# Four-slot edge buffers and a software-pipelined edge-network loop on the tensor engine

A Trainium2 kernel in raw Bass, reviewed for correctness before it was run.

## The reference

~~~python
import numpy as np
import jax
import jax.numpy as jnp
def _softmax(x, axis=-1):
    return jax.nn.softmax(x, axis=axis)
def _gelu(x):
    return jax.nn.gelu(x, approximate=True)
def _silu(x):
    return jax.nn.silu(x)
def _sigmoid(x):
    return jax.nn.sigmoid(x)
def _layernorm(x, axis=-1, eps=1e-05):
    m = jnp.mean(x, axis=axis, keepdims=True)
    v = jnp.var(x, axis=axis, keepdims=True)
    return (x - m) / jnp.sqrt(v + eps)
def _scatter_add(tgt, idx, src, axis=0):
    return tgt.at[idx].add(src)
def _segment_sum(src, seg, n):
    return jax.ops.segment_sum(src, seg, n)
kernel_name = 'mk_gnn_preln_d2_gnn_r8_678772'
def setup_inputs(seed: int=0):
    np.random.seed(seed)
    _w = jnp.asarray
    def _rec_inputs():
        import jax
        import jax.numpy as jnp
        _gk = jax.random.key(seed)
        x = -0.0001006 + 1 * jax.random.normal(jax.random.fold_in(_gk, 1), (6250, 96), jnp.float32)
        src = jax.random.randint(jax.random.fold_in(_gk, 2), (200000,), 0, 6250, jnp.int32)
        dst = jnp.minimum((6250 * jax.random.uniform(jax.random.fold_in(_gk, 3), (200000,)) ** 2.0).astype(jnp.int32), 49999)
        _o = jnp.argsort(dst, stable=True)
        src = src[_o]
        dst = dst[_o]
        edge_attr_17 = jax.random.uniform(jax.random.fold_in(_gk, 11), (200000, 17), jnp.float32, 0.0, 1)
        return (x, src, dst, edge_attr_17)
    x, src, dst, edge_attr_17 = _rec_inputs()
    def _L0_gnn_setup():
        import jax, jax.numpy as jnp
        import numpy as np
        N = 6250
        E = 100000
        D = 96
        ED = 17
        key = jax.random.key(seed)
        ks = jax.random.split(key, 12)
        x = jax.random.normal(ks[0], (N, D), dtype=jnp.float32)
        edge_index = jax.random.randint(ks[1], (2, E), 0, N, dtype=jnp.int64)
        edge_attr = jax.random.uniform(ks[2], (E, ED), dtype=jnp.float32)
        s = 1.0 / np.sqrt(ED)
        W1 = jax.random.uniform(ks[3], (D, ED), jnp.float32, -s, s)
        b1 = jax.random.uniform(ks[4], (D,), jnp.float32, -s, s)
        s = 1.0 / np.sqrt(D)
        W2 = jax.random.uniform(ks[5], (D, D), jnp.float32, -s, s)
        b2 = jax.random.uniform(ks[6], (D,), jnp.float32, -s, s)
        Ws = jax.random.uniform(ks[7], (D, D), jnp.float32, -s, s)
        bs = jax.random.uniform(ks[8], (D,), jnp.float32, -s, s)
        Wn = jax.random.uniform(ks[9], (D, D), jnp.float32, -s, s)
        bn = jax.random.uniform(ks[10], (D,), jnp.float32, -s, s)
        return {'x': x, 'edge_index': edge_index, 'edge_attr': edge_attr, 'W1': W1, 'b1': b1, 'W2': W2, 'b2': b2, 'Ws': Ws, 'bs': bs, 'Wn': Wn, 'bn': bn}
    _L0_gnn_all = _L0_gnn_setup()
    _L0_gnn_in = {k: v for k, v in _L0_gnn_all.items() if k in ('W1', 'b1', 'W2', 'b2', 'Ws', 'bs', 'Wn', 'bn')}
    del _L0_gnn_all
    def _L1_gnn_setup():
        import jax, jax.numpy as jnp
        import numpy as np
        N_NODES = 6250
        N_EDGES = 100000
        D_IN = 96
        D_OUT = 96
        key = jax.random.key(seed)
        k1, k2, k3, k4 = jax.random.split(key, 4)
        x = jax.random.normal(k1, (N_NODES, D_IN), dtype=jnp.float32)
        edge_index = jax.random.randint(k2, (2, N_EDGES), 0, N_NODES, dtype=jnp.int64)
        W = jax.random.normal(k3, (D_IN, D_OUT), dtype=jnp.float32) * (1.0 / np.sqrt(D_IN))
        b = jax.random.normal(k4, (D_OUT,), dtype=jnp.float32) * 0.01
        return {'x': x, 'edge_index': edge_index, 'W': W, 'b': b}
    _L1_gnn_all = _L1_gnn_setup()
    _L1_gnn_in = {k: v for k, v in _L1_gnn_all.items() if k in ('W', 'b')}
    del _L1_gnn_all
    return {'x': x, 'src': src, 'dst': dst, 'edge_attr_17': edge_attr_17, 'L0_gnn_W1': _L0_gnn_in['W1'], 'L0_gnn_b1': _L0_gnn_in['b1'], 'L0_gnn_W2': _L0_gnn_in['W2'], 'L0_gnn_b2': _L0_gnn_in['b2'], 'L0_gnn_Ws': _L0_gnn_in['Ws'], 'L0_gnn_bs': _L0_gnn_in['bs'], 'L0_gnn_Wn': _L0_gnn_in['Wn'], 'L0_gnn_bn': _L0_gnn_in['bn'], 'L1_gnn_W': _L1_gnn_in['W'], 'L1_gnn_b': _L1_gnn_in['b']}
def reference(x, src, dst, edge_attr_17, L0_gnn_W1, L0_gnn_b1, L0_gnn_W2, L0_gnn_b2, L0_gnn_Ws, L0_gnn_bs, L0_gnn_Wn, L0_gnn_bn, L1_gnn_W, L1_gnn_b):
    import jax
    import jax.numpy as jnp
    def _L0_gnn_ref(x, edge_index, edge_attr, W1, b1, W2, b2, Ws, bs, Wn, bn):
        import jax, jax.numpy as jnp
        import numpy as np
        N = 6250
        E = 100000
        D = 96
        ED = 17
        src, dst = (edge_index[0], edge_index[1])
        h = jax.nn.relu(edge_attr @ W1.T + b1)
        w = h @ W2.T + b2
        msg = w * x[src]
        agg = jax.ops.segment_sum(msg, dst, num_segments=x.shape[0])
        return jax.nn.relu(x @ Ws.T + bs + agg @ Wn.T + bn)
    def _L1_gnn_ref(x, edge_index, W, b):
        import jax, jax.numpy as jnp
        import numpy as np
        N_NODES = 6250
        N_EDGES = 100000
        D_IN = 96
        D_OUT = 96
        num_nodes = x.shape[0]
        src, dst = (edge_index[0], edge_index[1])
        messages = x[src] @ W + b
        out = jax.ops.segment_sum(messages, dst, num_segments=num_nodes)
        deg = jax.ops.segment_sum(jnp.ones((dst.shape[0],), dtype=x.dtype), dst, num_segments=num_nodes)
        deg = jnp.clip(deg, 1.0, None)
        return out / deg[:, None]
    edge_index = jnp.stack([src, dst])
    h = jnp.maximum(_layernorm(x, axis=-1), 0.0)
    x = x + _L0_gnn_ref(h, edge_index, edge_attr_17, L0_gnn_W1, L0_gnn_b1, L0_gnn_W2, L0_gnn_b2, L0_gnn_Ws, L0_gnn_bs, L0_gnn_Wn, L0_gnn_bn)
    h = jnp.maximum(_layernorm(x, axis=-1), 0.0)
    x = x + _L1_gnn_ref(h, edge_index, L1_gnn_W, L1_gnn_b)
    return x
_drawn_inputs = setup_inputs
def setup_inputs(seed=0):
    import zlib
    import numpy as np
    out = dict(_drawn_inputs(seed))
    spreads = {}
    factors = {'L1_gnn_b': 8.0}
    for name, (base, spread) in spreads.items():
        noise = np.random.default_rng([zlib.crc32(name.encode()), seed]).standard_normal(out[name].shape)
        drawn = base * np.exp(spread * noise) if base else spread * noise
        out[name] = jnp.asarray(drawn.astype(out[name].dtype))
    for name, factor in factors.items():
        out[name] = (out[name] * factor).astype(out[name].dtype)
    return out
~~~

## The kernel before

This version passed the check below.

~~~python
from contextlib import ExitStack
import concourse.bass as bass
from concourse import mybir
F32 = mybir.dt.float32
I32 = mybir.dt.int32
ALU = mybir.AluOpType
ACT = mybir.ActivationFunctionType
AX = mybir.AxisListType
P = 128
N = 6250
E = 200000
D = 96
DE = 17
D1 = D + 1
TILES = -(-N // P)
LAST = N - (TILES - 1) * P
NPAD = TILES * P
J = 8
GE = J * P
GROUPS = -(-E // GE)
EPAD = GROUPS * GE
STEPS = GROUPS // 2
Q = 7
TURNS = TILES // Q
HALF = 512
BP = 98
EPS = 1e-5
assert GROUPS % 2 == 0 and TILES % Q == 0 and GROUPS % BP == 0
def gnn_program(nc, x, src_ids, dst_ids, dst_flat, edge_attr, w1t, b1, w2t, b2, wst, bs, wnt, bn, w, b, out):
    table = [nc.dram_tensor(f"node_table{n}", (NPAD, D1), F32, kind="Internal").ap() for n in range(2)]
    bounds_dram = nc.dram_tensor("bounds_dram", (GROUPS, 2), I32, kind="Internal").ap()
    with ExitStack() as ctx:
        def sb(name, shape, dt=F32):
            return ctx.enter_context(nc.sbuf_tensor(name, shape, dt))
        def sem(name):
            return ctx.enter_context(nc.semaphore(name))
        x_sb = sb("x_sb", [P, TILES, D])
        xc = sb("xc", [P, TILES, D])
        h_sb = sb("h_sb", [P, TILES, D1])
        acc = sb("acc", [P, TILES, D1])
        stat = sb("stat", [P, 4, TILES])
        dst_i = sb("dst_i", [P, GROUPS * J], I32)
        dst_f = sb("dst_f", [P, GROUPS * J])
        dst_b = sb("dst_b", [BP, GROUPS // BP, GE], I32)
        bnd = sb("bnd", [BP, GROUPS // BP, 2], I32)
        bounds = sb("bounds", [1, GROUPS * 2], I32)
        node_no = sb("node_no", [P, NPAD])
        ident = sb("ident", [P, P])
        idx = [sb(f"idx{s}", [P, J], I32) for s in range(2)]
        gat = [sb(f"gat{s}", [P, J, D1]) for s in range(2)]
        ea = [sb(f"ea{s}", [DE, GE]) for s in range(2)]
        hid = sb("hid", [D1, GE])
        msg = sb("msg", [P, J, D])
        onehot = sb("onehot", [P, J, P])
        stage_h = sb("stage_h", [P, Q, D1])
        stage_a = sb("stage_a", [P, Q, D1])
        ht = sb("ht", [D1, Q, P])
        at = sb("at", [D1, Q, P])
        w1t_sb = sb("w1t_sb", [DE, D])
        b1_sb = sb("b1_sb", [D, 1])
        w2t_sb = sb("w2t_sb", [D1, D])
        wst_sb = sb("wst_sb", [D1, D])
        wnt_sb = sb("wnt_sb", [D1, D])
        w_sb = sb("w_sb", [D1, D])
        hid_ps = ctx.enter_context(nc.psum_tensor("hid_ps", [P, 2 * HALF], F32))
        w_ps = ctx.enter_context(nc.psum_tensor("w_ps", [P, J, P], F32))
        agg_ps = ctx.enter_context(nc.psum_tensor("agg_ps", [P, HALF], F32))
        node_ps = ctx.enter_context(nc.psum_tensor("node_ps", [P, J, P], F32))
        ht_ps = hid_ps[:, :].rearrange("p (q n) -> p q n", n=P)
        at_ps = w_ps
        x_zeroed = sem("x_zeroed")
        x_in = sem("x_in")
        dst_in = sem("dst_in")
        dstb_in = sem("dstb_in")
        weights_in = sem("weights_in")
        bounds_out = sem("bounds_out")
        bounds_in = sem("bounds_in")
        pool_consts = sem("pool_consts")
        bounds_ready = sem("bounds_ready")
        ones_ready = sem("ones_ready")
        dve_done = sem("dve_done")
        var_ready = sem("var_ready")
        std_ready = sem("std_ready")
        h_ready = sem("h_ready")
        table_out = sem("table_out")
        idx_in = [sem(f"idx_in{s}") for s in range(2)]
        ea_in = [sem(f"ea_in{s}") for s in range(2)]
        gat_in = [sem(f"gat_in{s}") for s in range(2)]
        gat_free = [sem(f"gat_free{s}") for s in range(2)]
        hid_done = sem("hid_done")
        relu_done = sem("relu_done")
        w_done = sem("w_done")
        msg_done = sem("msg_done")
        onehot_done = sem("onehot_done")
        agg_done = sem("agg_done")
        acc_added = sem("acc_added")
        layer_done = sem("layer_done")
        stage_done = sem("stage_done")
        trans_done = sem("trans_done")
        copied = sem("copied")
        node_done = sem("node_done")
        node_used = sem("node_used")
        out_ready = sem("out_ready")
        out_written = sem("out_written")
        block = ctx.enter_context(nc.Block())
        def nodes(t):
            return t.rearrange("(t p) d -> p t d", p=P)
        @block.sync
        def _(sp):
            sp.wait_ge(x_zeroed, 1)
            sp.dma_start(x_sb[:, 0:TILES - 1, :], nodes(x[0:(TILES - 1) * P, :])).then_inc(x_in, 16)
            sp.dma_start(x_sb[0:LAST, TILES - 1, :], x[(TILES - 1) * P:N, :]).then_inc(x_in, 16)
            sp.dma_start(dst_b[:, :, :], dst_flat.rearrange("(p q e) -> p q e", p=BP, e=GE)).then_inc(dstb_in, 16)
            sp.dma_start(dst_i[:, :], dst_ids).then_inc(dst_in, 16)
            for tile, array in ((w1t_sb[:, :], w1t), (b1_sb[:, :], b1), (w2t_sb[0:D, :], w2t), (w2t_sb[D:D1, :], b2),
                                (wst_sb[0:D, :], wst), (wst_sb[D:D1, :], bs), (wnt_sb[0:D, :], wnt),
                                (wnt_sb[D:D1, :], bn), (w_sb[0:D, :], w), (w_sb[D:D1, :], b)):
                sp.dma_start(tile, array).then_inc(weights_in, 16)
            sp.wait_ge(bounds_ready, 1)
            sp.dma_start(bounds_dram.rearrange("(p q) c -> p q c", p=BP), bnd[:, :, :]).then_inc(bounds_out, 16)
            sp.wait_ge(bounds_out, 16)
            sp.dma_start(bounds[:, :], bounds_dram.rearrange("g c -> (g c)").rearrange("(a n) -> a n", a=1)).then_inc(bounds_in, 16)
            for layer in range(2):
                sp.wait_ge(h_ready, layer + 1)
                sp.dma_start(nodes(table[layer]), h_sb[:, :, :]).then_inc(table_out, 16)
                with sp.Fori(0, STEPS) as it:
                    for s in range(2):
                        g = it * 2 + s
                        if layer == 0:
                            sp.wait_ge(hid_done, g * 2 + 2)
                            sp.dma_start(ea[s][:, :], edge_attr[bass.ds(g, 1), :, :].rearrange("g c e -> (g c) e")).then_inc(ea_in[s], 16)
                        sp.wait_ge(gat_free[s], it + (layer * STEPS + 1))
                        sp.dma_start(idx[s][:, :], src_ids[bass.ds(g, 1), :, :].rearrange("g p j -> (g p) j")).then_inc(idx_in[s], 16)
            sp.wait_ge(out_ready, 1)
            sp.dma_start(nodes(out[0:(TILES - 1) * P, :]), xc[:, 0:TILES - 1, :]).then_inc(out_written, 16)
            sp.dma_start(out[(TILES - 1) * P:N, :], xc[0:LAST, TILES - 1, :]).then_inc(out_written, 16)
            sp.wait_ge(out_written, 32)
        @block.gpsimd
        def _(pool):
            pool.iota(node_no[:, :], [[1, NPAD]], base=0, channel_multiplier=0,
                      allow_small_or_imprecise_dtypes=True).then_inc(pool_consts, 1)
            pool.memset(ident[:, :], 0.0).then_inc(pool_consts, 1)
            pool.wait_ge(pool_consts, 2)
            pool.affine_select(out=ident[:, :], in_=ident[:, :], compare_op=ALU.not_equal, fill=1.0, base=0,
                               pattern=[[-1, P]], channel_multiplier=1).then_inc(pool_consts, 1)
            for s in range(2):
                pool.sem_inc(gat_free[s], 1)
            for layer in range(2):
                pool.wait_ge(table_out, 16 * (layer + 1))
                with pool.Fori(0, STEPS) as it:
                    for s in range(2):
                        pool.wait_ge(gat_free[s], it + (layer * STEPS + 1))
                        pool.nop(nofuse=True)
                        pool.wait_ge(idx_in[s], it * 16 + (16 * layer * STEPS + 16))
                        pool.nop(nofuse=True)
                        for j in range(J):
                            pool.indirect_dma_start(gat[s][:, j, :], None, table[layer],
                                                    bass.IndirectOffsetOnAxis(ap=idx[s][:, j:j + 1], axis=0)).then_inc(gat_in[s], 16)
        @block.scalar
        def _(act):
            act.sem_inc(relu_done, 2)
            def root(n):
                act.wait_ge(var_ready, n + 1)
                nc.scalar.activation(stat[:, 2, :], stat[:, 1, :], ACT.Sqrt).then_inc(std_ready, 1)
            def to_sbuf(turns_before, both):
                with act.Fori(0, TURNS) as it:
                    act.wait_ge(trans_done, it + (turns_before + 1))
                    act.wait_ge(node_done, it + (turns_before + 1))
                    if both:
                        nc.scalar.activation(ht[:, :, :], ht_ps[0:D1, 0:Q, :], ACT.Copy)
                    nc.scalar.activation(at[:, :, :], at_ps[0:D1, 0:Q, :], ACT.Copy).then_inc(copied, 1)
            root(0)
            act.wait_ge(weights_in, 160)
            act.wait_ge(ones_ready, 1)
            with act.Fori(0, GROUPS) as g:
                for half in range(2):
                    act.wait_ge(hid_done, g * 2 + (half + 5))
                    if half == 0:
                        act.wait_ge(w_done, g + 1)
                    cols = slice(half * HALF, (half + 1) * HALF)
                    nc.scalar.activation(hid[0:D, cols], hid_ps[0:D, cols], ACT.Relu, bias=b1_sb[:, :]).then_inc(relu_done, 1)
            to_sbuf(0, True)
            root(1)
            to_sbuf(TURNS, False)
        @block.tensor
        def _(pe):
            pe.sem_inc(hid_done, 4)
            pe.sem_inc(w_done, 1)
            pe.sem_inc(node_done, 1)
            pe.wait_ge(weights_in, 160)
            pe.wait_ge(pool_consts, 3)
            pe.wait_ge(bounds_in, 16)
            pairs = pe.alloc_register("pe_pairs")
            pe.reg_mov(pairs, 0)
            def aggregate(layer, g, rhs, width):
                first = pe.value_load(bounds[0:1, bass.ds(g * 2, 1)], min_val=0, max_val=TILES - 1)
                end = pe.value_load(bounds[0:1, bass.ds(g * 2 + 1, 1)], min_val=1, max_val=TILES)
                with pe.Fori(first, end) as blk:
                    n = pe.snap(pairs)
                    pe.wait_ge(onehot_done, n + 1)
                    pe.wait_ge(acc_added, n + 1)
                    for j in range(J):
                        last = nc.tensor.matmul(agg_ps[:, 0:width], onehot[:, j, :], rhs[:, j, :], start=(j == 0), stop=(j == J - 1))
                    last.then_inc(agg_done, 1)
                    pe.reg_add(pairs, pairs, 1)
            with pe.Fori(0, STEPS) as it:
                for s in range(2):
                    g = it * 2 + s
                    pe.wait_ge(ea_in[s], it * 16 + 16)
                    for half in range(2):
                        pe.wait_ge(relu_done, g * 2 + (half + 1))
                        cols = slice(half * HALF, (half + 1) * HALF)
                        last = nc.tensor.matmul(hid_ps[0:D, cols], w1t_sb[:, :], ea[s][:, cols], start=True, stop=True)
                        last.then_inc(hid_done, 1)
                    pe.wait_ge(msg_done, g + 1)
                    for half in range(2):
                        pe.wait_ge(relu_done, g * 2 + (half + 3))
                        for j in range(half * J // 2, (half + 1) * J // 2):
                            last = nc.tensor.matmul(w_ps[:, j, 0:D], hid[:, j * P:(j + 1) * P], w2t_sb[:, :], start=True, stop=True)
                    last.then_inc(w_done, 1)
                    pe.wait_ge(msg_done, g + 2)
                    aggregate(0, g, msg, D)
            with pe.Fori(0, TURNS) as it:
                pe.wait_ge(stage_done, it + 1)
                for q in range(Q):
                    nc.tensor.transpose(ht_ps[0:D1, q, :], stage_h[:, q, :], ident[:, :])
                    last = nc.tensor.transpose(at_ps[0:D1, q, :], stage_a[:, q, :], ident[:, :])
                last.then_inc(trans_done, 1)
                pe.wait_ge(copied, it + 1)
                pe.wait_ge(node_used, it + 1)
                for q in range(Q):
                    nc.tensor.matmul(node_ps[:, q, 0:D], ht[:, q, :], wst_sb[:, :], start=True, stop=False)
                    last = nc.tensor.matmul(node_ps[:, q, 0:D], at[0:D, q, :], wnt_sb[0:D, :], start=False, stop=True)
                last.then_inc(node_done, 1)
            with pe.Fori(0, STEPS) as it:
                for s in range(2):
                    g = it * 2 + s
                    pe.wait_ge(gat_in[s], it * (16 * J) + (16 * J * (STEPS + 1)))
                    aggregate(1, g, gat[s], D1)
            with pe.Fori(0, TURNS) as it:
                pe.wait_ge(stage_done, it + (TURNS + 1))
                for q in range(Q):
                    last = nc.tensor.transpose(at_ps[0:D1, q, :], stage_a[:, q, :], ident[:, :])
                last.then_inc(trans_done, 1)
                pe.wait_ge(copied, it + (TURNS + 1))
                pe.wait_ge(node_used, it + (TURNS + 1))
                for q in range(Q):
                    last = nc.tensor.matmul(node_ps[:, q, 0:D], at[:, q, :], w_sb[:, :], start=True, stop=True)
                last.then_inc(node_done, 1)
        @block.vector
        def _(dve):
            steps = [0]
            def step(ins):
                steps[0] += 1
                ins.then_inc(dve_done, 1)
                dve.wait_ge(dve_done, steps[0])
            def bcast(a):
                return a.unsqueeze(2).to_broadcast([P, TILES, D])
            def layernorm(n):
                step(nc.vector.reduce_sum(stat[:, 0, :], x_sb[:, :, :], axis=AX.X))
                step(nc.vector.tensor_single_scalar(stat[:, 0, :], stat[:, 0, :], 1.0 / D, ALU.mult))
                step(nc.vector.tensor_tensor(xc[:, :, :], x_sb[:, :, :], bcast(stat[:, 0, :]), ALU.subtract))
                step(nc.vector.tensor_tensor(h_sb[:, :, 0:D], xc[:, :, :], xc[:, :, :], ALU.mult))
                step(nc.vector.reduce_sum(stat[:, 1, :], h_sb[:, :, 0:D], axis=AX.X))
                nc.vector.tensor_scalar(stat[:, 1, :], stat[:, 1, :], 1.0 / D, EPS, ALU.mult, ALU.add).then_inc(var_ready, 1)
                dve.wait_ge(std_ready, n + 1)
                step(nc.vector.reciprocal(stat[:, 3, :], stat[:, 2, :]))
                nc.vector.scalar_tensor_tensor(h_sb[:, :, 0:D], xc[:, :, :], 0.0, bcast(stat[:, 3, :]), ALU.max, ALU.mult).then_inc(h_ready, 1)
            def aggregate(g, pairs, width):
                first = dve.value_load(bounds[0:1, bass.ds(g * 2, 1)], min_val=0, max_val=TILES - 1)
                end = dve.value_load(bounds[0:1, bass.ds(g * 2 + 1, 1)], min_val=1, max_val=TILES)
                ids = dst_f[:, bass.ds(g * J, J)].unsqueeze(2).to_broadcast([P, J, P])
                with dve.Fori(first, end) as blk:
                    n = dve.snap(pairs)
                    nos = node_no[:, bass.ds(blk * P, P)].unsqueeze(1).to_broadcast([P, J, P])
                    nc.vector.tensor_tensor(onehot[:, :, :], nos, ids, ALU.is_equal).then_inc(onehot_done, 1)
                    dve.wait_ge(acc_added, n + 1)
                    dve.wait_ge(agg_done, n + 1)
                    acc_blk = acc[:, bass.ds(blk, 1), 0:width].rearrange("p a d -> p (a d)")
                    nc.vector.tensor_tensor(acc_blk, acc_blk, agg_ps[:, 0:width], ALU.add).then_inc(acc_added, 1)
                    dve.reg_add(pairs, pairs, 1)
            nc.vector.memset(x_sb[:, TILES - 1, :], 0.0).then_inc(x_zeroed, 1)
            nc.vector.memset(hid[D:D1, :], 1.0).then_inc(ones_ready, 1)
            step(nc.vector.memset(h_sb[:, :, D:D1], 1.0))
            nc.vector.memset(acc[:, :, :], 0.0).then_inc(acc_added, 1)
            dve.wait_ge(dstb_in, 16)
            step(nc.vector.tensor_reduce(bnd[:, :, 0], dst_b[:, :, :], axis=AX.X, op=ALU.min))
            step(nc.vector.tensor_reduce(bnd[:, :, 1], dst_b[:, :, :], axis=AX.X, op=ALU.max))
            step(nc.vector.tensor_single_scalar(bnd[:, :, :], bnd[:, :, :], 7, ALU.logical_shift_right))
            nc.vector.tensor_single_scalar(bnd[:, :, 1], bnd[:, :, 1], 1, ALU.add).then_inc(bounds_ready, 1)
            dve.wait_ge(dst_in, 16)
            step(nc.vector.tensor_copy(dst_f[:, :], dst_i[:, :]))
            dve.wait_ge(x_in, 32)
            layernorm(0)
            dve.wait_ge(weights_in, 160)
            step(nc.vector.tensor_tensor(wst_sb[D:D1, :], wst_sb[D:D1, :], wnt_sb[D:D1, :], ALU.add))
            dve.wait_ge(bounds_in, 16)
            dve.wait_ge(pool_consts, 1)
            pairs = dve.alloc_register("dve_pairs")
            dve.reg_mov(pairs, 0)
            dve.sem_inc(msg_done, 1)
            with dve.Fori(0, STEPS) as it:
                for s in range(2):
                    g = it * 2 + s
                    dve.wait_ge(gat_in[s], it * (16 * J) + 16 * J)
                    dve.wait_ge(w_done, g + 2)
                    nc.vector.tensor_tensor(msg[:, :, :], w_ps[:, :, 0:D], gat[s][:, :, 0:D], ALU.mult).then_inc(msg_done, 1)
                    dve.wait_ge(msg_done, g + 2)
                    dve.sem_inc(gat_free[s], 1)
                    aggregate(g, pairs, D)
            n = dve.snap(pairs)
            dve.wait_ge(acc_added, n + 1)
            dve.sem_inc(node_used, 1)
            with dve.Fori(0, TURNS) as it:
                dve.wait_ge(node_done, it + 1)
                nc.vector.tensor_copy(stage_h[:, :, :], h_sb[:, bass.ds(it * Q, Q), :])
                nc.vector.tensor_copy(stage_a[:, :, :], acc[:, bass.ds(it * Q, Q), :]).then_inc(stage_done, 1)
                dve.wait_ge(node_done, it + 2)
                tiles = x_sb[:, bass.ds(it * Q, Q), :]
                nc.vector.scalar_tensor_tensor(tiles, node_ps[:, 0:Q, 0:D], 0.0, tiles, ALU.max, ALU.add).then_inc(node_used, 1)
            dve.wait_ge(node_used, TURNS + 1)
            step(nc.vector.memset(acc[:, :, :], 0.0))
            layernorm(1)
            with dve.Fori(0, STEPS) as it:
                for s in range(2):
                    g = it * 2 + s
                    aggregate(g, pairs, D1)
                    n = dve.snap(pairs)
                    dve.wait_ge(agg_done, n)
                    dve.sem_inc(gat_free[s], 1)
            n = dve.snap(pairs)
            dve.wait_ge(acc_added, n + 1)
            step(nc.vector.tensor_single_scalar(stat[:, 0, :], acc[:, :, D], 1.0, ALU.max))
            step(nc.vector.reciprocal(stat[:, 1, :], stat[:, 0, :]))
            with dve.Fori(0, TURNS) as it:
                dve.wait_ge(node_done, it + (TURNS + 1))
                nc.vector.tensor_copy(stage_a[:, :, :], acc[:, bass.ds(it * Q, Q), :]).then_inc(stage_done, 1)
                dve.wait_ge(node_done, it + (TURNS + 2))
                o = xc[:, bass.ds(it * Q, Q), :]
                r = stat[:, 1, bass.ds(it * Q, Q)].unsqueeze(2).to_broadcast([P, Q, D])
                nc.vector.tensor_tensor(o, node_ps[:, 0:Q, 0:D], r, ALU.mult).then_inc(node_used, 1)
            dve.wait_ge(node_used, 2 * TURNS + 1)
            nc.vector.tensor_tensor(xc[:, :, :], xc[:, :, :], x_sb[:, :, :], ALU.add).then_inc(out_ready, 1)
def kernel(x, src, dst, edge_attr_17, L0_gnn_W1, L0_gnn_b1, L0_gnn_W2, L0_gnn_b2, L0_gnn_Ws, L0_gnn_bs,
           L0_gnn_Wn, L0_gnn_bn, L1_gnn_W, L1_gnn_b):
    import numpy as np
    import concourse.bacc as bacc
    from concourse.bass_utils import run_bass_kernel_spmd
    def padded(a, fill):
        return np.concatenate([np.asarray(a), np.full((EPAD - E, *a.shape[1:]), fill, np.asarray(a).dtype)])
    src_p = padded(src, 0).reshape(GROUPS, J, P)
    dst_p = padded(dst, NPAD - 1)
    ea_p = padded(edge_attr_17, 0).reshape(GROUPS, GE, DE)
    arrays = {
        "x": x,
        "src_ids": src_p.transpose(0, 2, 1),
        "dst_ids": dst_p.reshape(GROUPS * J, P).T,
        "dst_flat": dst_p,
        "edge_attr": ea_p.transpose(0, 2, 1),
        "w1t": np.asarray(L0_gnn_W1).T, "b1": np.asarray(L0_gnn_b1).reshape(D, 1),
        "w2t": np.asarray(L0_gnn_W2).T, "b2": np.asarray(L0_gnn_b2).reshape(1, D),
        "wst": np.asarray(L0_gnn_Ws).T, "bs": np.asarray(L0_gnn_bs).reshape(1, D),
        "wnt": np.asarray(L0_gnn_Wn).T, "bn": np.asarray(L0_gnn_bn).reshape(1, D),
        "w": L1_gnn_W, "b": np.asarray(L1_gnn_b).reshape(1, D),
    }
    nc = bacc.Bacc("TRN2", target_bir_lowering=False, num_devices=1)
    arrays = {k: np.ascontiguousarray(v) for k, v in arrays.items()}
    aps = [nc.dram_tensor(k, v.shape, mybir.dt.from_np(v.dtype), kind="ExternalInput").ap() for k, v in arrays.items()]
    out = nc.dram_tensor("out", (N, D), F32, kind="ExternalOutput").ap()
    gnn_program(nc, *aps, out)
    return run_bass_kernel_spmd(nc, [arrays], core_ids=[0]).results[0]["out"]
~~~

## The change

The change deepens the gather, index and edge-attribute buffers from two slots to four (`S = 4`), so that loads run further ahead of compute. On the tensor engine the layer-0 loop is skewed by one group. The first edge-MLP matmul of group g+1 is issued before the aggregation of group g and its second matmul after it, so the ReLU on the scalar engine overlaps the one-hot aggregation. A prologue starts group 0, and the last step is unrolled so that the final group issues no further edge work.

~~~diff
--- before.py
+++ after.py
@@ -18,15 +18,16 @@
 J = 8
 GE = J * P
 GROUPS = -(-E // GE)
 EPAD = GROUPS * GE
-STEPS = GROUPS // 2
+S = 4
+STEPS = GROUPS // S
 Q = 7
 TURNS = TILES // Q
 HALF = 512
 BP = 98
 EPS = 1e-5
-assert GROUPS % 2 == 0 and TILES % Q == 0 and GROUPS % BP == 0
+assert GROUPS % S == 0 and TILES % Q == 0 and GROUPS % BP == 0
 def gnn_program(nc, x, src_ids, dst_ids, dst_flat, edge_attr, w1t, b1, w2t, b2, wst, bs, wnt, bn, w, b, out):
     table = [nc.dram_tensor(f"node_table{n}", (NPAD, D1), F32, kind="Internal").ap() for n in range(2)]
     bounds_dram = nc.dram_tensor("bounds_dram", (GROUPS, 2), I32, kind="Internal").ap()
     with ExitStack() as ctx:
@@ -45,11 +46,11 @@
         bnd = sb("bnd", [BP, GROUPS // BP, 2], I32)
         bounds = sb("bounds", [1, GROUPS * 2], I32)
         node_no = sb("node_no", [P, NPAD])
         ident = sb("ident", [P, P])
-        idx = [sb(f"idx{s}", [P, J], I32) for s in range(2)]
-        gat = [sb(f"gat{s}", [P, J, D1]) for s in range(2)]
-        ea = [sb(f"ea{s}", [DE, GE]) for s in range(2)]
+        idx = [sb(f"idx{s}", [P, J], I32) for s in range(S)]
+        gat = [sb(f"gat{s}", [P, J, D1]) for s in range(S)]
+        ea = [sb(f"ea{s}", [DE, GE]) for s in range(S)]
         hid = sb("hid", [D1, GE])
         msg = sb("msg", [P, J, D])
         onehot = sb("onehot", [P, J, P])
         stage_h = sb("stage_h", [P, Q, D1])
@@ -82,12 +83,12 @@
         var_ready = sem("var_ready")
         std_ready = sem("std_ready")
         h_ready = sem("h_ready")
         table_out = sem("table_out")
-        idx_in = [sem(f"idx_in{s}") for s in range(2)]
-        ea_in = [sem(f"ea_in{s}") for s in range(2)]
-        gat_in = [sem(f"gat_in{s}") for s in range(2)]
-        gat_free = [sem(f"gat_free{s}") for s in range(2)]
+        idx_in = [sem(f"idx_in{s}") for s in range(S)]
+        ea_in = [sem(f"ea_in{s}") for s in range(S)]
+        gat_in = [sem(f"gat_in{s}") for s in range(S)]
+        gat_free = [sem(f"gat_free{s}") for s in range(S)]
         hid_done = sem("hid_done")
         relu_done = sem("relu_done")
         w_done = sem("w_done")
         msg_done = sem("msg_done")
@@ -123,10 +124,10 @@
             for layer in range(2):
                 sp.wait_ge(h_ready, layer + 1)
                 sp.dma_start(nodes(table[layer]), h_sb[:, :, :]).then_inc(table_out, 16)
                 with sp.Fori(0, STEPS) as it:
-                    for s in range(2):
-                        g = it * 2 + s
+                    for s in range(S):
+                        g = it * S + s
                         if layer == 0:
                             sp.wait_ge(hid_done, g * 2 + 2)
                             sp.dma_start(ea[s][:, :], edge_attr[bass.ds(g, 1), :, :].rearrange("g c e -> (g c) e")).then_inc(ea_in[s], 16)
                         sp.wait_ge(gat_free[s], it + (layer * STEPS + 1))
@@ -142,14 +143,14 @@
             pool.memset(ident[:, :], 0.0).then_inc(pool_consts, 1)
             pool.wait_ge(pool_consts, 2)
             pool.affine_select(out=ident[:, :], in_=ident[:, :], compare_op=ALU.not_equal, fill=1.0, base=0,
                                pattern=[[-1, P]], channel_multiplier=1).then_inc(pool_consts, 1)
-            for s in range(2):
+            for s in range(S):
                 pool.sem_inc(gat_free[s], 1)
             for layer in range(2):
                 pool.wait_ge(table_out, 16 * (layer + 1))
                 with pool.Fori(0, STEPS) as it:
-                    for s in range(2):
+                    for s in range(S):
                         pool.wait_ge(gat_free[s], it + (layer * STEPS + 1))
                         pool.nop(nofuse=True)
                         pool.wait_ge(idx_in[s], it * 16 + (16 * layer * STEPS + 16))
                         pool.nop(nofuse=True)
@@ -173,9 +174,9 @@
             act.wait_ge(weights_in, 160)
             act.wait_ge(ones_ready, 1)
             with act.Fori(0, GROUPS) as g:
                 for half in range(2):
-                    act.wait_ge(hid_done, g * 2 + (half + 5))
+                    act.wait_ge(hid_done, g * 2 + (half + 1 + 2 * S))
                     if half == 0:
                         act.wait_ge(w_done, g + 1)
                     cols = slice(half * HALF, (half + 1) * HALF)
                     nc.scalar.activation(hid[0:D, cols], hid_ps[0:D, cols], ACT.Relu, bias=b1_sb[:, :]).then_inc(relu_done, 1)
@@ -183,9 +184,9 @@
             root(1)
             to_sbuf(TURNS, False)
         @block.tensor
         def _(pe):
-            pe.sem_inc(hid_done, 4)
+            pe.sem_inc(hid_done, 2 * S)
             pe.sem_inc(w_done, 1)
             pe.sem_inc(node_done, 1)
             pe.wait_ge(weights_in, 160)
             pe.wait_ge(pool_consts, 3)
@@ -202,25 +203,36 @@
                     for j in range(J):
                         last = nc.tensor.matmul(agg_ps[:, 0:width], onehot[:, j, :], rhs[:, j, :], start=(j == 0), stop=(j == J - 1))
                     last.then_inc(agg_done, 1)
                     pe.reg_add(pairs, pairs, 1)
-            with pe.Fori(0, STEPS) as it:
-                for s in range(2):
-                    g = it * 2 + s
-                    pe.wait_ge(ea_in[s], it * 16 + 16)
-                    for half in range(2):
-                        pe.wait_ge(relu_done, g * 2 + (half + 1))
-                        cols = slice(half * HALF, (half + 1) * HALF)
-                        last = nc.tensor.matmul(hid_ps[0:D, cols], w1t_sb[:, :], ea[s][:, cols], start=True, stop=True)
-                        last.then_inc(hid_done, 1)
-                    pe.wait_ge(msg_done, g + 1)
-                    for half in range(2):
-                        pe.wait_ge(relu_done, g * 2 + (half + 3))
-                        for j in range(half * J // 2, (half + 1) * J // 2):
-                            last = nc.tensor.matmul(w_ps[:, j, 0:D], hid[:, j * P:(j + 1) * P], w2t_sb[:, :], start=True, stop=True)
-                    last.then_inc(w_done, 1)
-                    pe.wait_ge(msg_done, g + 2)
-                    aggregate(0, g, msg, D)
+            def hidden(g, s, use):
+                pe.wait_ge(ea_in[s], use * 16 + 16)
+                for half in range(2):
+                    pe.wait_ge(relu_done, g * 2 + (half + 1))
+                    cols = slice(half * HALF, (half + 1) * HALF)
+                    nc.tensor.matmul(hid_ps[0:D, cols], w1t_sb[:, :], ea[s][:, cols], start=True, stop=True).then_inc(hid_done, 1)
+            def edge_weights(g):
+                pe.wait_ge(msg_done, g + 1)
+                for half in range(2):
+                    pe.wait_ge(relu_done, g * 2 + (half + 3))
+                    for j in range(half * J // 2, (half + 1) * J // 2):
+                        last = nc.tensor.matmul(w_ps[:, j, 0:D], hid[:, j * P:(j + 1) * P], w2t_sb[:, :], start=True, stop=True)
+                last.then_inc(w_done, 1)
+            def group0(it, s, last=False):
+                g = it * S + s
+                if not last:
+                    hidden(g + 1, (s + 1) % S, it + (s + 1) // S)
+                pe.wait_ge(msg_done, g + 2)
+                aggregate(0, g, msg, D)
+                if not last:
+                    edge_weights(g + 1)
+            hidden(0, 0, 0)
+            edge_weights(0)
+            with pe.Fori(0, STEPS - 1) as it:
+                for s in range(S):
+                    group0(it, s)
+            for s in range(S):
+                group0(STEPS - 1, s, last=(s == S - 1))
             with pe.Fori(0, TURNS) as it:
                 pe.wait_ge(stage_done, it + 1)
                 for q in range(Q):
                     nc.tensor.transpose(ht_ps[0:D1, q, :], stage_h[:, q, :], ident[:, :])
@@ -232,10 +244,10 @@
                     nc.tensor.matmul(node_ps[:, q, 0:D], ht[:, q, :], wst_sb[:, :], start=True, stop=False)
                     last = nc.tensor.matmul(node_ps[:, q, 0:D], at[0:D, q, :], wnt_sb[0:D, :], start=False, stop=True)
                 last.then_inc(node_done, 1)
             with pe.Fori(0, STEPS) as it:
-                for s in range(2):
-                    g = it * 2 + s
+                for s in range(S):
+                    g = it * S + s
                     pe.wait_ge(gat_in[s], it * (16 * J) + (16 * J * (STEPS + 1)))
                     aggregate(1, g, gat[s], D1)
             with pe.Fori(0, TURNS) as it:
                 pe.wait_ge(stage_done, it + (TURNS + 1))
@@ -299,10 +311,10 @@
             pairs = dve.alloc_register("dve_pairs")
             dve.reg_mov(pairs, 0)
             dve.sem_inc(msg_done, 1)
             with dve.Fori(0, STEPS) as it:
-                for s in range(2):
-                    g = it * 2 + s
+                for s in range(S):
+                    g = it * S + s
                     dve.wait_ge(gat_in[s], it * (16 * J) + 16 * J)
                     dve.wait_ge(w_done, g + 2)
                     nc.vector.tensor_tensor(msg[:, :, :], w_ps[:, :, 0:D], gat[s][:, :, 0:D], ALU.mult).then_inc(msg_done, 1)
                     dve.wait_ge(msg_done, g + 2)
@@ -321,10 +333,10 @@
             dve.wait_ge(node_used, TURNS + 1)
             step(nc.vector.memset(acc[:, :, :], 0.0))
             layernorm(1)
             with dve.Fori(0, STEPS) as it:
-                for s in range(2):
-                    g = it * 2 + s
+                for s in range(S):
+                    g = it * S + s
                     aggregate(g, pairs, D1)
                     n = dve.snap(pairs)
                     dve.wait_ge(agg_done, n)
                     dve.sem_inc(gat_free[s], 1)
~~~

## The check

The check is the build for the chip, then a run in the instruction-level simulator with its race detector on. The run must end, and the outputs must be finite and agree with the reference within bounds. The ways it can end:

A. it passes
B. a data race: two accesses to the same memory (SBUF, PSUM or DRAM) that nothing orders, a PSUM bank conflict among them
C. a semaphore race: a wait that different increments can meet, or an increment or clear that is not ordered with a wait and can change what the wait sees
D. deadlock or hang: instructions wait on each other for ever, whether the build finds the cycle, the simulator stops, or the run times out
E. NaN or inf turns up in an output or on the way
F. wrong values: finite, but they differ from the reference by more than the check allows
G. a read of memory that was never written or still holds another tile's data, or an access out of bounds
H. the build refuses the kernel: no space, an operand or instruction that the hardware rules do not allow, or a check of the builder such as low-precision accumulation
I. the chip stops the program with an error

## The review, before the run

**Trip counts.** `GROUPS` = 196, `S` = 4 and `STEPS` = 49, so the assertion holds. The prologue runs `hidden(0, 0, 0)` and `edge_weights(0)`. The loop `Fori(0, STEPS - 1)` covers g = 0..191 and issues edge work for 1..192. The unrolled tail covers g = 192..195 and issues edge work for 193..195. Each group is issued exactly once.

The slot and use of g+1 are `(s + 1) % S` and `it + (s + 1) // S`. At s = 3 that is slot 0, use it+1, which is right.

**ea[s].** SP overwrites it after `sp.wait_ge(hid_done, g * 2 + 2)`. The seed is 2·S = 8, and `hidden(g-4)` brings the count to 8 + 2(g-3) = 2g+2, an exact match. Each slot has its own semaphore and one load in flight. PE waits `use * 16 + 16`.

**hid_ps.** ACT waits `g * 2 + (half + 1 + 2 * S)`, which is the seed plus this half's matmul. PE rewrites a half after `relu_done` reaches 2g+half+1, meaning the previous group's ReLU of that half with the seed of 2. The halves are separate banks, so ACT reading one while PE writes the other is legal.

**hid.** ACT writes group g after `w_done` ≥ g+1, so `edge_weights(g-1)` has finished reading. PE reads after `relu_done` ≥ 2g+half+3. The ones row is ordered through `ones_ready`, then ACT, then `relu_done`.

**w_ps.** `edge_weights(g+1)` waits `msg_done` ≥ g+2, so the DVE read of group g is over. DVE waits `w_done` ≥ g+2 before reading group g. Moving these matmuls behind the aggregation removes no ordering.

**msg, onehot, agg_ps.** DVE stays in `aggregate(g)` until `agg_done` covers every block, so msg(g+1) and the next one-hot cannot overtake PE reads. PE waits `acc_added` before it writes agg_ps again.

**PSUM aliases.** `ht_ps` reuses hid_ps. PE's last `edge_weights(195)` waited `relu_done` 394 = 2 + 392. `at_ps` reuses w_ps. The last `group0` waited `msg_done` 197 = 1 + 196. Both are closed before the transposes.

**gat and idx.** `gat_free[s]` starts at 1 and gains 49 in layer 0. That gives 50, the layer-1 wait at it = 0 (`layer * STEPS + 1`). `gat_in` totals 128·49 after layer 0, and the first layer-1 wait is 128·50. `idx_in` waits use `16 * layer * STEPS + 16`. All scale with `STEPS`.

**Deadlock.** This cycle deserves the most suspicion: PE now needs ea(g+1) before aggregating g, while SP must pass the `gat_free` wait of group g to reach that load. That wait needs only msg(g-4), which DVE has finished by then. The ea(g+1) wait itself needs only `hidden(g-3)`. At g = 3, ea(4) needs `hid_done` 10 = 8 + 2, given by group 0. ACT's ReLU of g+1 needs `edge_weights(g)`, issued earlier. DVE in `aggregate(g)` needs only PE's aggregation, which does not depend on `edge_weights(g+1)`. No cycle remains.

**Space.** The SBUF tensors sum to about 179,000 bytes per partition, up by about 14.5 KB, within the roughly 208 KiB that the Trainium skill's SBUF page leaves usable. PSUM stays at seven banks. At most 32 gathers of 128 rows are outstanding, 4096 row descriptors in all. At 16 bytes each that is 64 KiB per ring side, small beside a carveout of 16 KiB per partition.

**Build.** The place that deserves the least trust is the unrolled tail. It passes Python integers through `bass.ds(g * 2, 1)`, opens a register-bounded `Fori` outside any other loop, and, together with the four-slot loops, raises the PE `value_load` pairs from 4 to 12. Their lives are short, so register pressure should not grow much. `last` is a parameter in `group0` and a separate local in the helpers.

**Numerics.** The operands, the dtypes and the order of adds into `acc` are unchanged.

A 0.88, B 0.03, C 0.02, D 0.02, E 0.005, F 0.01, G 0.005, H 0.025, I 0.005

Forecast: A

## The result

The version passed the check.

## Which parts matter

Each of these was run through the same check:

- the change without its part at lines 49 to 89 (from `idx = [sb(f"idx{s}", [P, J], I32) for s in range(2)]`) of the kernel before: was refused by the build ("IndexError: list index out of range /   line 382, in kernel: gnn_program(nc, *aps, out) /   line 109, in gnn_program: @block.sync")
- the change without its part at lines 151 to 177 (from `for s in range(2):`) of the kernel before: read memory that it had not written, or went out of bounds ("RuntimeError: Attempt to read data for psum tensor hid_ps (id: 1) accessed memory that's uninitialized")
- the change without its part at lines 187 to 222 (from `pe.sem_inc(hid_done, 4)`) of the kernel before: deadlocked ("DeadlockException: Deadlock detected! / simulate(): machine quiescent with 22 timeline(s) still parked — deadlock: /   core 0 I-1050: parked on SemWait { wait: SyncWait { sync_type: semaphore, id: 133, ant_name: Some("w_done"), wait_mode: sem_ge_reg, wait_value: None, wait_reg: Some("DVE_tmp_1047") }, receive_overhead_ns: 7 }")

## Why

**The `hid_done` seed and its waits.** PE seeds the semaphore with `pe.sem_inc(hid_done, 2 * S)`, which is 8. ACT waits `g * 2 + (half + 1 + 2 * S)`, so group 0's first half needs 9: the seed plus its own matmul. SP refills a slot after `sp.wait_ge(hid_done, g * 2 + 2)`. The first four groups need at most 8, so the seed alone admits them. Group 4 needs 10, which arrives when `hidden(0, 0, 0)` has read `ea[0]`.

Two of the runs fit a mismatch in this pair.
- Without the part at lines 151 to 177, ACT still waits `half + 5`, that is 5 for the first half, against a seed of 8. The seed alone lets ACT through before any matmul, and the run stopped on "psum tensor hid_ps" being uninitialized.
- Without the part at lines 187 to 222 the seed is 4. In PE's order come group 0's two hidden matmuls (`hid_done` reaches 6), then the wait for `relu_done` 3, then the second matmuls that raise `w_done`. In ACT's order the wait for `hid_done` 9 comes before the first ReLU, which raises `relu_done` above its seed of 2. So ACT waits for PE, and PE waits for ACT. DVE's order puts the wait for `w_done` 2 before its first message multiply, and `w_done` stays at 1. The tool's parked wait on `w_done`, with a DVE register, agrees.

**The skewed loop.** `hidden(g + 1, ...)` overwrites `hid_ps` one half at a time, each after `pe.wait_ge(relu_done, g * 2 + (half + 1))`, where `g` is the helper's own argument, here the new group. ACT overwrites `hid` only after `act.wait_ge(w_done, g + 1)`, so the previous group's second matmuls have read it. `edge_weights(g + 1)` overwrites `w_ps` only after `msg_done` ≥ g+2, when DVE has finished reading group g.

The use number `it + (s + 1) // S` matters at s = 3, where group g+1 sits in slot 0 of the next trip. With plain `it`, the `ea_in[0]` wait would already be met by the previous load, and nothing would order PE's read with the new one (not run).

**The tail.** `last=(s == S - 1)` stops PE from asking for group 196. Without it PE would wait for `ea_in[0]` = 49·16 + 16 = 800, while SP issues 49 loads, or 784: a hang (not run).

**Slot reuse.** DVE waits for all eight gathers (`16 * J` per trip), multiplies, waits `msg_done` ≥ g+2, and only then raises `gat_free[s]`. That one increment frees both `gat[s]` and `idx[s]`. In layer 1 it follows `dve.wait_ge(agg_done, n)`. Every block range is non-empty because `end` is the maximum block plus one, so `agg_done` covers the group.

**Buffers and indices.** Without the part at lines 49 to 89 the lists keep two entries while the loops index four. The build stopped with "IndexError: list index out of range" in the sync block.

**What the evidence does not settle.** Each left-out part bundles several edits. The run without lines 151 to 177 stopped at ACT's early read, so the two-slot gather loop never showed its own effect. The run without lines 187 to 222 changed the seed and the loop together; its old loop would also have covered only 49·2 = 98 of 196 groups. The skew with two slots, and four slots without the skew, are not run. Nothing shown measures a gain in speed.

## On a chip

By the code, four slots allow up to 32 gathers outstanding on the Pool queue where the earlier version allowed 16; the Trainium skill's "Debugging Trainium Hangs" lists too many descriptors for the SBUF carveout on that queue as a cause of hangs. The review's estimate of 64 KiB per ring side suggests room, but no run shown was on a chip, so this and any gain in speed stay open.

## The review in hindsight

The forecast was right. The deciding step was pairing each wait with its seed in numbers: "The seed is 2·S = 8, and `hidden(g-4)` brings the count to 8 + 2(g-3) = 2g+2, an exact match", together with ACT's "seed plus this half's matmul". Both runs that failed in the simulator fit a mismatch in that pair.

The deadlock paragraph also did real work. It put SP's program order (the `gat_free` wait of group g before the load for g+1) beside PE's new order, and showed that the `ea_in` and `gat_free` waits reach back to earlier groups, and that the ACT and DVE waits it named need work that PE issues without waiting on them in turn.

There is one real gap. In its `gat` and `idx` paragraph the review checked only counts. It did not say that in layer 0 DVE's `gat_free` increment comes after the full `gat_in` wait and the `msg_done` wait, and in layer 1 after the `agg_done` wait, which is what orders the rewriting of both buffers. The lines are in the unchanged DVE code and do close the point.

Its least trust went to the build of the unrolled tail, which went through.

## What to carry to other kernels

When the number of buffer slots changes, list every semaphore seed and every wait constant derived from it, and compute the first trip's values on each engine. Here a seed larger than the wait allowed for led to a read of unwritten PSUM, and a smaller one led to a deadlock. In that deadlock the parked wait the tool printed, on `w_done`, was downstream of the mismatch on `hid_done`, so trace back from the printed wait. Check as well that lists of tiles and semaphores grow with the loops that index them.
